# A change to a kernel

A Trainium2 kernel in raw Bass. Each change is traced through the code before it is run; then its result is given, and at the end why.

## The inputs

From the reference program:

~~~python
kernel_name = 'mk_decoder_preln_d1_seqx_r8_495d3c'
~~~

The reference program's inputs, by name, type and shape:

~~~text
x: float32 [4, 256, 256]
ctx_512: float32 [4, 256, 64]
L0_attn_Wqkv: float32 [768, 256]
L0_attn_Wout: float32 [256, 256]
L0_xattn_Wq: float32 [64, 64]
L0_xattn_Wk: float32 [64, 64]
L0_xattn_gamma_raw: float32 []
L0_ffn_gate_w: float32 [256, 64]
L0_ffn_bias: float32 [64]
L0_ffn_w_gate: float32 [64, 256, 96]
L0_ffn_w_up: float32 [64, 256, 96]
L0_ffn_w_down: float32 [64, 96, 256]
L0_ffn_ws_gate: float32 [256, 96]
L0_ffn_ws_up: float32 [256, 96]
L0_ffn_ws_down: float32 [96, 256]
~~~

## The kernel

This version passes the check below. Parts that the changes do not touch are left out, as marked.

~~~python
from contextlib import ExitStack
import numpy as np
import concourse.bass as bass
from concourse import mybir
F32 = mybir.dt.float32
BF16 = mybir.dt.bfloat16
I32 = mybir.dt.int32
ALU = mybir.AluOpType
ACT = mybir.ActivationFunctionType
AX = mybir.AxisListType.X
P = 128
B, S, E = 4, 256, 256
T = B * S
NT = T // P
TPB = S // P
H, D = 16, 16
# ... lines 17 to 19 left out
NE, KE, FF = 64, 6, 96
NG, KG = 8, 4
# ... lines 22 to 28 left out
GROUPS = ((0, 2), (2, 4), (4, 6), (6, 8))
NG2 = len(GROUPS)
RA = 8
RP = 22
ROW = E + NE
QR = P // 4
LONG, REST = QR, CAP - QR
TPG = 3
NTL = NSM * TPG
TOP = 8 * T
# ... lines 39 to 47 stand in the diff
NQ = TPG
NS = NTL - NQ
WARM_IN, WARM = 10, 12
EPS = 1e-5
NEG = -1e30
TERMS_Q = (0, 0, 0, 1, 1, 2)
TERMS_K = (0, 1, 2, 0, 1, 0)
KT = len(TERMS_Q) * D
HPC = P // D
STEPS = [(step[:-1] if step[0] not in "FGK" else step[0], int(step[-1] if step[0] not in "FGK" else step[1:])) for step in """
    A1a0 X00 X10 A1b0 X20 A1a1 F12 A1c0 A2a0 X21 A1b1 A2b0 F4 A1c1 A2c0 F8 X30 A2d0 MT0 A1a2 A2a1 F4 A1d0 F12 X31 A1b2
    A2b1 A1a3 A1d1 F5 U00 U10 F4 A2c1 F2 U20 U30 A2d1 A1c2 A2a2 U40 R0 F4 A2b2 U50 F1 A2c2 A1d2 A1b3 MS0 F5 A2d2 F7 MT1
# ... lines 60 to 66 stand in the diff
T_UNITS = [("T", 1, 0), ("T", 0, 0), ("T", 0, 1), ("T", 1, 1), ("T", 0, 2), ("T", 0, 3)]
AREAS = {"gen": [], "proj": [], "unit": [], "out": []}
# ... lines 69 to 79 stand in the diff
        AREAS["out"] += [(0, _b - 1), (1, _b - 1)]
    if _st[0] == "U":
        _n = int(_st[1])
        AREAS["unit"] += [(T_UNITS[_n], _b - 1)] * (_b >= 1) + [(S_UNITS[_n], _b)] * (_b < B)
AREAS["unit"] += [("sg", 0), ("sg", 1)]
AREAS["gen"] += [("turned", NG2 - 1), ("slots", 0)]
LOGITS = [("out" if ("D3b", n) in BESIDE else "gen", ("lg", n)) for n in range(NG2)]
def nth(area, name):
    return AREAS[area].index(name)
def decoder_kernel(nc, x, cosT, sinT, ctxT, wxT, wqkvT, woT, gamma, gate_w, bias, w_gu, w_dn, ws_gu, ws_dn, out):
    token_dram = nc.dram_tensor("token_rows", [T + 1, ROW], F32, kind="Internal").ap()
    z_dram = nc.dram_tensor("expert_rows", [T * 8, E], F32, kind="Internal").ap()
    with ExitStack() as ctx:
# ... lines 93 to 96 left out
        def sem(name):
            return ctx.enter_context(nc.semaphore(name))
        res = sb("res", [P, NT, E])
        rows = sb("rows", [P, NT, ROW])
        x3 = rows[:, :, 0:E]
        share = rows[:, :, E:ROW]
        x3T = sb("x3T", [P, 2, T])
        adj = sb("adj", [P, NT, S])
        ring = sb("ring", [P, RA, 2, 2, 2, FF])
        ring_dn = sb("ring_dn", [P, RA, 2, E])
        identf = sb("identf", [P, P])
# ... lines 108 to 120 left out
        mv = sb("mv", [P, 3, TPB, 2])
        st6 = sb("st6", [P, TPB, 6])
        rstd = sb("rstd", [P, 3, TPB])
        srs = sb("srs", [P, TPB])
        gam = sb("gam", [P, 4])
        blank = sb("blank", [P, ROW])
        zero = blank[:, 0:E]
        cexp = sb("cexp", [P, 2])
        shift = sb("shift", [P, 3, TPB])
        grow = sb("grow", [P, TPB])
# ... lines 131 to 146 left out
        AT = "attention"
# ... lines 148 to 159 left out
        wo = cut(AT, 2, E)
        masks, masksT = cut(AT, P, dt=BF16), cut(AT, P, dt=BF16)
        sel = cut(AT, H, dt=BF16)
        late = ring[:, RA - 6:].rearrange("p r e c g f -> p (r e c g f)")[:, 0:H * S].bitcast(BF16).rearrange("p (a h s) -> p a h s", a=2, h=H)
# ... lines 164 to 173 left out
        onT = cut(AT, 2, S)
        rec = cut(AT, TPB, H)
        mix = otok
# ... lines 177 to 228 left out
        unit = pb("unit", [P, 2, 1024])
        proj = pb("proj", [P, 1024])
        gen = pb("gen", [P, 512])
# ... lines 232 to 238 left out
        table_out = sem("table_out")
        z_zeroed = sem("z_zeroed")
        ring_in = [sem(f"ring_in{i}") for i in range(RP)]
        gathered = [sem(f"gathered{i}") for i in range(NTL)]
        scattered = [sem(f"scattered{i}") for i in range(NY)]
        z_in = [sem(f"z_in{i}") for i in range(NZ)]
        out_done = [sem(f"out_done{i}") for i in range(NZ)]
        dve_step, act_step, pool_step = sem("dve_step"), sem("act_step"), sem("pool_step")
        full = {a: sem(f"{a}_full") for a in AREAS}
        free = {"gen": sem("gen_free"), "proj": sem("proj_free"), "out": sem("out_free"),
                "unit": [sem("unit_free0"), sem("unit_free1")]}
        ident_ready, pads_ready, const_ready, order_ready, pick_ready, moe_pads = (
            sem(n) for n in ("ident_ready", "pads_ready", "const_ready", "order_ready", "pick_ready", "moe_pads"))
# ... lines 252 to 257 stand in the diff
        x3_ready = sem("x3_ready")
        code_ready, share_ready, slots_ready = sem("code_ready"), sem("share_ready"), sem("slots_ready")
        sh_act = sem("sh_act")
        index_ready, weight_ready = sem("index_ready"), sem("weight_ready")
        xt_full, xt_free, gu_full, act_ready, hid_ready, ht_full, ht_free, y_full, y_free = (
            sem(n) for n in ("xt_full", "xt_free", "gu_full", "act_ready", "hid_ready", "ht_full", "ht_free",
                             "y_full", "y_free"))
        fin_ready, count_ready, hot_ready, last_full = (
            sem(n) for n in ("fin_ready", "count_ready", "hot_ready", "last_full"))
        def filled(eng, area, name):
            eng.wait_ge(full[area], nth(area, name) + 1)
        def emptied(eng, area, name):
            n = nth(area, name)
            if area == "unit":
                eng.wait_ge(free["unit"][n % 2], n // 2 + 1)
            else:
                eng.wait_ge(free[area], n + 1)
        def unit_free(name):
            return free["unit"][nth("unit", name) % 2]
        def unit_at(name):
            return unit[:, nth("unit", name) % 2, :]
        def gate_up_weights(p):
            s = p % RP
            if s < RA:
                return ring[:, s].rearrange("p e c g f -> p e c (g f)")
            return ring2[:, s - RA, 0:8 * FF].rearrange("p (e c n) -> p e c n", e=2, c=2)
        def down_weights(p):
            s = p % RP
            return ring_dn[:, s] if s < RA else ring2[:, s - RA, 8 * FF:].rearrange("p (e n) -> p e n", e=2)
        def probs_at(key):
# ... lines 288 to 295 stand in the diff
        block = ctx.enter_context(nc.Block())
        @block.sync
        def _(sp):
            xv = x.rearrange("(t p) e -> p t e", p=P)
            sp.dma_start(ctxs[0:DC, :], ctxT).then_inc(ctx_in, 16)
            sp.dma_start(wx[0:DC, :, 0:DC], wxT.rearrange("a k n -> k a n")).then_inc(ctx_in, 16)
            sp.dma_start(res[:, 0:TPB, :], xv[:, 0:TPB, :]).then_inc(x_in[0], 16)
            sp.dma_start(wqkv, wqkvT.rearrange("(c p) n -> p c n", p=P)).then_inc(wqkv_in, 16)
            sp.dma_start(cosb, cosT).then_inc(rope_in, 16)
            sp.dma_start(sinb, sinT).then_inc(rope_in, 16)
            sp.dma_start(gam[:, 0:1], gamma.to_broadcast((P, 1))).then_inc(gamma_in, 16)
            for b in range(1, B):
                sp.dma_start(res[:, TPB * b:TPB * b + TPB, :], xv[:, TPB * b:TPB * b + TPB, :]).then_inc(x_in[b], 16)
            sp.dma_start(wo, woT.rearrange("(c p) n -> p c n", p=P)).then_inc(wo_in, 16)
            sp.dma_start(gatew[:, :, :], gate_w.rearrange("(c p) n -> p c n", p=P)).then_inc(moe_in, 16)
            sp.dma_start(wsgu[:, :, :], ws_gu.rearrange("(c p) n -> p c n", p=P)).then_inc(moe_in, 16)
            sp.dma_start(wsdn[:, :], ws_dn).then_inc(moe_in, 16)
            sp.dma_start(biasb[:, :], bias.to_broadcast((P, NE))).then_inc(moe_in, 16)
            def ring_fill(p):
                sp.dma_start(gate_up_weights(p).rearrange("p e c n -> p (e c n)"), w_gu[p]).then_inc(ring_in[p % RP], 16)
                sp.dma_start(down_weights(p)[0:FF].rearrange("p e n -> p (e n)"), w_dn[p]).then_inc(ring_in[p % RP], 16)
            def stack(b, j):
                sp.wait_ge((part0, part1, part2)[j], b + 1)
                for a, dst, terms in ((0, qst, TERMS_Q), (1, kst, TERMS_K)):
                    src = parts[b % 2][:, j, 2 * a:2 * a + 2, :].rearrange("p c s -> p (c s)")
                    for n, term in enumerate(terms):
# ... lines 322 to 328 stand in the diff
                        filled(sp, "unit", (T_UNITS[-1], b - 3))
                    for j in range(3):
                        stack(b, j)
                    if b == B - 1:
                        sp.wait_ge(zero_ready, 1)
                        sp.dma_start(token_dram[T:T + 1], blank[0:1, :]).then_inc(table_out, 16)
# ... lines 335 to 348 stand in the diff
                ring_fill(p + RP)
            for s in range(NY):
                sp.wait_ge(scattered[s], 16 * len(range(s, NS, NY)))
            zv = z_dram.rearrange("(t p k) n -> t p k n", p=P, k=8)
            ov = out.rearrange("(t p) e -> t p e", p=P)
            def rows_in(i):
                t, cols = PIECES[i]
                sp.dma_start(zin[:, i % NZ, :, cols], zv[t, :, 0:KE, cols]).then_inc(z_in[i % NZ], 16)
            for i in range(NZ):
                rows_in(i)
            for i, (t, cols) in enumerate(PIECES):
                sp.wait_ge(fin_ready, i + 1)
# ... lines 361 to 366 left out
        def _(pe):
            mm = nc.tensor.matmul
            def claim(area, name):
                n = nth(area, name)
                if area == "unit":
                    if n >= 2:
                        pe.wait_ge(free["unit"][n % 2], n // 2)
                elif n >= 1:
                    pe.wait_ge(free[area], n)
            def context_projection(m):
                area, name, to = (("proj", ("QT", 0), proj), ("unit", ("KT", 0), unit_at(("KT", 0))))[m]
# ... lines 378 to 384 left out
            def similarity(u):
# ... lines 386 to 388 left out
                to = unit_at(("sim", u))
# ... lines 390 to 418 left out
            def s_unit(b, key):
# ... lines 420 to 422 left out
                for j in range(1024 // n):
                    h = 1024 // n * u + j
                    area = unit_at((key, b))[:, j * n:(j + 1) * n]
# ... lines 426 to 428 left out
            def t_unit(b, key):
# ... lines 430 to 432 left out
                for j in range(1024 // w):
                    h = 1024 // w * u + j
                    area = unit_at((key, b))[:, j * w:(j + 1) * w]
# ... lines 436 to 464 left out
            def units(n):
                def step(b):
# ... lines 467 to 470 left out
                    if b >= 1:
                        t_unit(b - 1, T_UNITS[n])
                    if b < B:
                        s_unit(b, S_UNITS[n])
                    if b >= 1 and n >= 3:
                        pv(b - 1, n - 3)
                return step
            def last_outputs(b):
# ... lines 479 to 490 stand in the diff
                for t in range(TPB):
                    for hg in range(4):
                        last = nc.tensor.transpose(proj[:, (4 * t + hg) * P:(4 * t + hg + 1) * P], oT[:, hg, t * P:(t + 1) * P], identf[:, :])
                last.then_inc(full["proj"], 1)
            def heads_by_dim(b):
                claim("gen", ("onT", b))
                emptied(pe, "proj", ("otok", b))
                for c in range(2):
                    for t in range(TPB):
                        last = nc.tensor.transpose(gen[:, (2 * c + t) * P:(2 * c + t + 1) * P], otok[:, t, c * P:(c + 1) * P], identf[:, :])
                last.then_inc(full["gen"], 1)
            def project_out(b):
                claim("gen", ("att", b))
                emptied(pe, "gen", ("onT", b))
                pe.wait_ge(wo_in, 16)
# ... lines 506 to 515 stand in the diff
                last.then_inc(full["gen"], 1)
            def router(b):
                area, to = LOGITS[b][0], outp if ("D3b", b) in BESIDE else gen
                claim(*LOGITS[b])
                emptied(pe, "gen", ("x3T", b))
                pe.wait_ge(moe_in, 64)
                for t in range(TPB):
                    for c in range(2):
                        g = TPB * b + t
                        last = mm(to[:, t * NE:(t + 1) * NE], x3T[:, c, g * P:(g + 1) * P], gatew[:, c, :], start=(c == 0), stop=(c == 1))
                last.then_inc(full[area], 1)
# ... lines 527 to 533 left out
            def turn_codes(n):
                claim("gen", ("turned", n))
                pe.wait_ge(code_ready, n + 1)
                for t in range(*GROUPS[n]):
                    at, to = NE * (n < NG2 - 1 and t >= HALF), (t - GROUPS[n][0]) * P
                    last = mm(gen[at:at + NE, to:to + P], code[:, t, :], identf[:, :], start=True, stop=True, tile_position=(0, at))
                last.then_inc(full["gen"], 1)
            def slots_by_tile():
                claim("gen", ("slots", 0))
                pe.wait_ge(slots_ready, 2)
                for q in range(4):
                    to = gen[QR * q:QR * q + QR, 0:NTL].rearrange("p (g k) -> p g k", k=TPG)
# ... lines 546 to 631 left out
            for t in range(NT):
                to = tail_area[t][:, 0:E]
# ... lines 634 to 639 left out
        def _(sc):
            steps = [0]
            act_fn = nc.scalar.activation
# ... lines 643 to 649 left out
            def similarity(u):
                of = unit_at(("sim", u))
                for h in range(2):
                    if u == 0 and h == 0:
                        sc.wait_ge(sim_first, 1)
                    else:
                        filled(sc, "unit", ("sim", u))
                    t = 4 * u + TPB * h
                    nc.scalar.copy(simS[:, t:t + TPB, :].rearrange("p t s -> p (t s)"), of[:, TPB * S * h:TPB * S * (h + 1)]).then_inc(sim_ready, 1)
            def gates(u):
                if u == 0:
                    sc.wait_ge(gamma_in, 16)
                    act_fn(gam[:, 1:2], gam[:, 0:1], ACT.Sigmoid).then_inc(gamma_sig, 1)
                act_fn(adj[:, 4 * u:4 * u + 4, :].rearrange("p t s -> p (t s)"), unit_at(("sim", u)), ACT.Sigmoid,
# ... lines 664 to 670 stand in the diff
            def rows_of(b):
                return res[:, TPB * b:TPB * b + TPB, :]
            def norm1(b):
                if b >= 2:
                    filled(sc, "gen", ("xnT", b - 2))
                spread(xn[:, b % 2], rows_of(b), "ln1", b).then_inc(xn_ready, 1)
# ... lines 677 to 687 stand in the diff
                nc.scalar.copy(xnT[:, b % 2].rearrange("p c s -> p (c s)"), gen[:, :]).then_inc(free["gen"], 1)
            def values(b):
                filled(sc, "gen", ("v", b))
                if b == 0:
                    sc.wait_ge(vaug_ready, 1)
                if b >= 3:
                    filled(sc, "out", (1, b - 3))
                nc.scalar.copy(vaug[:, b % 3, :, :, 0:D], gen[:, :].rearrange("p (t h d) -> p t h d", t=TPB, h=H)).then_inc(free["gen"], 1)
            def first_part(b):
                sc.wait_ge(roped, b + 1)
                if b >= 2:
                    sc.wait_ge(stack_in[b - 2], 16 * 2 * len(TERMS_Q))
# ... lines 700 to 734 left out
            def scores(b):
                if b == 0:
                    filled(sc, "gen", ("v", B - 1))
                area, of = LOGITS[b][0], outp if ("D3b", b) in BESIDE else gen
                filled(sc, *LOGITS[b])
                act_fn(score[:, TPB * b:TPB * b + TPB, :], of[:, 0:TPB * NE].rearrange("p (t e) -> p t e", t=TPB), ACT.Sigmoid).then_inc(free[area], 1)
            def copy_codes(n):
                filled(sc, "gen", ("turned", n))
                t0, t1 = GROUPS[n]
                if n == NG2 - 1:
                    ins = act_fn(late_codes[0:NE, LISTED:], gen[0:NE, 0:TPB * P], ACT.Copy, scale=-1.0)
                for at, u0, u1 in ((0, t0, min(t1, HALF)), (NE, max(t0, HALF), t1)) if n < NG2 - 1 else ():
                    if u0 < u1:
                        ins = act_fn(early[at:at + NE, (u0 % HALF) * P:(u0 % HALF + u1 - u0) * P],
                                     gen[at:at + NE, (u0 - t0) * P:(u1 - t0) * P], ACT.Copy, scale=-1.0)
                ins.then_inc(free["gen"], 1)
            def shared_silu(n):
                filled(sc, "unit", ("sg", n))
                act_fn(ssh[0:FF, n * 512:(n + 1) * 512], unit_at(("sg", n))[0:FF, 0:512], ACT.Silu).then_inc(sh_act, 1)
            run = {"X0": lambda b: copy_queries(), "X2": similarity, "X3": gates,
                   "A1a": norm1, "D2": mixing, "N": moe_input, "A1b": norm_dims, "A1d": values, "A2b": first_part, "A2d": second_part, "ME": last_outputs,
                   "D1d": output_dims, "D3a": x3_dims, "D3b": scores, "P": copy_codes, **{f"U{n}": exponentials(n) for n in range(6)}}
            for stage, b in STEPS:
# ... lines 758 to 763 stand in the diff
            for m in range(NB + 3):
                if 0 <= m - 1 < NB:
                    n = m - 1
                    k = len(BUNDLES[n])
                    sc.wait_ge(gu_full, n + 1)
                    if n >= 2:
                        sc.wait_ge(hid_ready, n - 1)
                    gates = unit[:, 1, (n % 2) * 512:(n % 2) * 512 + k * E].rearrange("p (j w) -> p j w", j=k)
                    act_fn(act[:, n % 2, 0:k, :], gates[:, :, 0:FF], ACT.Silu).then_inc(act_ready, 1)
                if 0 <= m - 3 < NB:
                    n = m - 3
                    sc.wait_ge(y_full, n + 1)
# ... lines 776 to 784 left out
        def _(gp):
            steps = [0]
            def link(ins):
                steps[0] += 1
                ins.then_inc(pool_step, 1)
                gp.wait_ge(pool_step, steps[0])
            pool = nc.gpsimd
            link(pool.memset(cexp[:, 0:1], -0.5))
            link(pool.memset(identf[:, :], 0.0))
            pool.affine_select(out=identf[:, :], in_=identf[:, :], compare_op=ALU.not_equal, fill=1.0,
                               base=0, pattern=[[-1, P]], channel_multiplier=1).then_inc(ident_ready, 1)
            gp.wait_ge(ident_ready, 1)
# ... lines 797 to 802 stand in the diff
                pool.tensor_scalar(nmean[:, :], mv[:, k, :, 0], -1.0, None, ALU.mult)
                link(pool.tensor_scalar(srs[:, :], mv[:, k, :, 1], EPS, None, ALU.add))
                link(pool.tensor_tensor(rstd[:, k, :], srs[:, :], cexp[:, 0:1].broadcast_to((P, TPB)), ALU.pow))
                if kind == "ln2":
                    link(pool.tensor_scalar(rstd[:, k, :], rstd[:, k, :], gam[:, 2:3], None, ALU.mult))
                    link(pool.tensor_scalar(grow[:, :], rstd[:, k, :], 1.0, None, ALU.add))
                pool.tensor_tensor(shift[:, k, :], nmean[:, :], rstd[:, k, :], ALU.mult).then_inc(norm_ready, 1)
                gp.wait_ge(norm_ready, n + 1)
            def constants():
                link(pool.memset(vaug.rearrange("p a t h d -> p (a t h d)"), 0.0))
                pool.memset(vaug[:, :, :, :, D:D + 1].rearrange("p a t h o -> p (a t h) o"), 1.0).then_inc(vaug_ready, 1)
                gp.wait_ge(vaug_ready, 1)
# ... lines 815 to 823 left out
                for j in range(3):
                    end = pool.affine_select(out=sel, in_=sel, compare_op=ALU.not_equal, fill=1.0, base=-16 * j,
# ... lines 826 to 835 left out
            def moe_constants():
                link(pool.memset(owner[:, :, :], 1.0))
                for k, step, size, first in ((0, QR, QR, 0), (1, QR, QR, P), (2, REST, REST, 0)):
                    of = owner[:, k, :]
# ... lines 840 to 877 left out
                pool.memset(cand[:, :, NE:], 3 * NEG).then_inc(pick_ready, 1)
            last_token = gp.to_reg(T)
            last_row = gp.to_reg(T * 8 - 1)
            run = {"V": routing_constants, "A1a": lambda b: inverse_root("ln1", b), "A2a": times_sin, "A2b": rope_sum, "A2c": first_rest, "A2d": third_part,
                   "D1e": lambda b: inverse_root("ln2", b), "D2": lambda b: inverse_root("ln3", b)}
            for stage, b in STEPS:
                if (stage, b) == ("X0", 0):
                    constants()
                if stage in run:
                    run[stage](b)
            gp.wait_ge(spread_ready, B)
            pool.iota(count, pattern=[[1, T]], base=0, channel_multiplier=0, allow_small_or_imprecise_dtypes=True).then_inc(count_ready, 1)
            link(pool.memset(xgX.rearrange("p g v c s -> p (g v c s)"), 0.0))
            filled(gp, "gen", ("att", B - 1))
            pool.memset(hidX, 0.0).then_inc(moe_pads, 1)
            def gather(i):
                pool.indirect_dma_start(out=xg[:, i, :], out_offset=None, in_=token_dram,
                                        in_offset=bass.IndirectOffsetOnAxis(ap=slot_from[:, i:i + 1], axis=0),
                                        bounds_check=last_token, oob_is_err=False).then_inc(gathered[i], 16)
            def scatter(i):
                gp.wait_ge(y_free, i + 1)
                pool.indirect_dma_start(out=z_dram, out_offset=bass.IndirectOffsetOnAxis(ap=slot_row[:, i:i + 1], axis=0),
                                        in_=y_at(i), in_offset=None, bounds_check=last_row,
                                        oob_is_err=False).then_inc(scattered[i % NY], 16)
            gp.wait_ge(index_ready, 1)
            gp.wait_ge(table_out, 16 * (B + 1))
            for i in range(LEAD):
                gather(i)
            gp.wait_ge(z_zeroed, 16 * NT)
# ... lines 907 to 911 left out
        def _(ve):
            steps = [0]
            v = nc.vector
            def mark(ins):
                steps[0] += 1
                ins.then_inc(dve_step, 1)
                return steps[0]
            def need(n):
                ve.wait_ge(dve_step, n)
            def link(ins):
                need(mark(ins))
            def adjacency():
                rounds = (TOPA - 1) // 8
                col = (TOPA - 1) % 8
                for t in range(0, NT, 2):
# ... lines 927 to 940 left out
                    for i in range(2):
                        need(last[i])
                        ins = v.scalar_tensor_tensor(adj[:, t + i, :], simS[:, t + i, :], best[:, i, col:col + 1], adj[:, t + i, :], ALU.is_ge, ALU.mult)
                        if i == 0:
                            end = mark(ins)
# ... lines 946 to 956 left out
            def stats(kind, b, src):
                k = int(kind[2]) - 1
                if NORMS.index((kind, b)):
                    ve.wait_ge(var_ready, NORMS.index((kind, b)))
                ends = [mark(v.bn_stats(st6[:, t, :], src[:, t, :])) for t in range(TPB)]
                if kind == "ln1" and b:
                    ve.wait_ge(xn_ready, b)
                if kind == "ln3" and b:
                    ve.wait_ge(x3_ready, b)
                for t in range(TPB):
                    need(ends[t])
                    ins = v.bn_aggr(mv[:, k, t, :], st6[:, t, :])
                ins.then_inc(var_ready, 1)
# ... lines 970 to 977 left out
            def rows_of(b):
                return res[:, TPB * b:TPB * b + TPB, :]
            def adj_of(b):
                return adj[:, TPB * b:TPB * b + TPB, :]
# ... lines 982 to 984 left out
            def rope_products(b):
# ... lines 986 to 990 left out
                ins = v.stream_shuffle(qks.rearrange("p m s -> p (m s)"), proj[:, :], [i ^ HPC for i in range(32)])
                if b == 0:
                    done = mark(ins)
                else:
                    ins.then_inc(shuffled, 1)
                v.tensor_tensor(qkc, pv, cosb.unsqueeze(1).broadcast_to((P, 4, S)), ALU.mult).then_inc(free["proj"], 1)
# ... lines 997 to 1018 left out
                    v.tensor_copy(nmT, genb[:, 0:S]).then_inc(free["gen"], 1)
            def maxima(i):
                def step(b):
                    if b == B:
                        return
                    key = S_UNITS[i]
                    _, t, u = key
                    n = P * (t + 1)
                    c = 1024 // n
                    filled(ve, "unit", (key, b))
                    v.tensor_reduce(nmax[:, t, c * u:c * u + c], unit_at((key, b)).rearrange("p (h k) -> p h k", k=n), axis=AX,
                                    op=ALU.max, negate=True).then_inc(unit_free((key, b)), 1)
                return step
            def shift_parts(b):
                if b == B:
                    return
                emptied(ve, "unit", (S_UNITS[-1], b))
                emptied(ve, "unit", (S_UNITS[-2], b))
                if b >= 1:
                    filled(ve, "gen", ("mT", b - 1))
                link(v.tensor_copy(nmp[:, :, 0:H], nmax))
                link(v.tensor_tensor(nmr, nmax, nmp[:, :, 0:H], ALU.subtract))
# ... lines 1041 to 1048 stand in the diff
                link(v.reciprocal(rec, ov[:, :, :, D]))
                if b >= 1:
# ... lines 1051 to 1069 stand in the diff
                ts = slice(t0, t1)
                gs = slice(t0 * NG, t1 * NG)
                if n == 0:
                    ve.wait_ge(stack_in[B - 1], 16 * 2 * len(TERMS_Q))
                    filled(ve, "gen", ("v", B - 1))
                    ve.wait_ge(pick_ready, 1)
                emptied(ve, *LOGITS[n])
                done = mark(v.tensor_tensor(sbias[:, ts], score[:, ts], biasb[:, :].unsqueeze(1).broadcast_to((P, nt, NE)), ALU.add))
# ... lines 1078 to 1100 left out
                done = mark(v.tensor_tensor(gsum[:, ts, 0:NG], tg(hi3), tg(lo3), ALU.add))
                yield
                need(done)
                for t in range(t0, t1):
                    done = mark(v.max(gtop[:, t, :], gsum[:, t, 0:NG]))
                    yield
                need(done)
                done = mark(v.tensor_copy(gpick[:, ts, 0:KG], gtop[:, ts, 0:KG]))
                yield
                need(done)
                for t in range(t0, t1):
                    done = mark(v.match_replace(gout[:, t, :], gpick[:, t, :], gsum[:, t, :], -NEG))
                    yield
                need(done)
                done = mark(v.tensor_scalar(gpen[:, ts], gout[:, ts, 0:NG], -NEG / 10, NEG, ALU.is_lt, ALU.mult))
                yield
                need(done)
                done = mark(v.tensor_tensor(cand[:, ts, 0:NE].rearrange("p t (g j) -> p t g j", g=NG),
# ... lines 1119 to 1122 left out
                for t in range(t0, t1):
                    done = mark(v.max(etop[:, t, :], cand[:, t, 0:NE]))
                    yield
                need(done)
                done = mark(v.tensor_copy(epick[:, ts, 0:KE], etop[:, ts, 0:KE]))
                yield
                need(done)
                for t in range(t0, t1):
                    done = mark(v.match_replace(eout[:, t, :], epick[:, t, :], cand[:, t, :], -NEG))
                    yield
                need(done)
                done = mark(v.tensor_scalar(chosen[:, ts], eout[:, ts, 0:NE], -NEG / 10, None, ALU.is_ge))
# ... lines 1135 to 1145 left out
                for t in range(t0, t1):
                    ins = v.scalar_tensor_tensor(code[:, t, :], rank[:, t, :], code0[:, t:t + 1], chosen[:, t, :], ALU.subtract, ALU.mult)
# ... lines 1148 to 1151 left out
                done = mark(v.reciprocal(wsum[:, ts], wsum[:, ts]))
# ... lines 1153 to 1185 left out
                v.tensor_scalar(slot_row[:, :], gen[:, 0:NTL], -1.0, float(TOP), ALU.mult, ALU.add).then_inc(free["gen"], 1)
# ... lines 1187 to 1192 left out
            def route_next(n):
# ... lines 1194 to 1197 left out
            def shared_hidden(n):
                ve.wait_ge(sh_act, n + 1)
                cols = slice(n * 512, (n + 1) * 512)
                v.tensor_tensor(hsh[0:FF, cols], ssh[0:FF, cols], unit_at(("sg", n))[0:FF, 512:1024], ALU.mult).then_inc(unit_free(("sg", n)), 1)
            def slot_weights(g):
                for i in range(TPG * g, TPG * g + TPG):
                    ve.wait_ge(gathered[i], 16)
                own = xg[:, TPG * g:TPG * g + TPG, E + EPG * g:E + EPG * g + EPG]
                need(mark(v.tensor_tensor(wpick, own, owner[:, :, :], ALU.mult)))
                v.reduce_sum(wslot[:, TPG * g:TPG * g + TPG], wpick, axis=AX).then_inc(weight_ready, 1)
                ve.wait_ge(weight_ready, g + 1)
            def one_hot(q):
                if q == 0:
                    ve.wait_ge(count_ready, 1)
                v.tensor_scalar(hot[:, q, :], count, slot_token[:, q:q + 1], None, ALU.is_equal).then_inc(hot_ready, 1)
# ... lines 1213 to 1219 stand in the diff
                if stage == "G":
                    route_some(b)
                if stage == "D1a":
                    while at_tile[0] < TPB * (b + 1):
                        fill(1)
                if stage in run:
                    run[stage](b)
# ... lines 1227 to 1232 left out
            for m in range(NB + 3):
                if m < NB:
# ... lines 1235 to 1241 left out
                    for j, i in enumerate(BUNDLES[m]):
                        src = unit[:, 0, at + j * E:at + (j + 1) * E]
                        if kinds[j] == 2:
                            for u in range(2):
                                half = slice(REST * u, REST * u + REST)
                                ins = v.tensor_copy(xgX[:, (i // TPG) % 2, u].rearrange("p c (q s) -> p (c q) s", q=4)[:, :, half],
                                                    src.rearrange("p (a s) -> p a s", s=QR)[:, :, half])
                        elif 2 in kinds or len(kinds) == 1:
                            ins = v.tensor_copy(xgT[:, m % 2, j].rearrange("p c s -> p (c s)"), src)
                        elif j == 1:
                            ins = v.tensor_copy(xgT[:, m % 2].rearrange("p j c s -> p (j c s)"), unit[:, 0, at:at + 2 * E])
# ... lines 1253 to 1261 left out
                if 0 <= m - 2 < NB:
# ... lines 1263 to 1267 left out
                    for j, i in enumerate(BUNDLES[n]):
                        src = outp[0:FF, j * P:(j + 1) * P]
                        if kinds[j] == 2:
                            for u in range(2):
                                half = slice(REST * u, REST * u + REST)
                                ins = v.tensor_copy(hidX[0:FF, (i // TPG) % 2, u].rearrange("p (q s) -> p q s", s=QR)[:, :, half],
                                                    src.rearrange("p (q s) -> p q s", s=QR)[:, :, half])
                        elif 2 in kinds or len(kinds) == 1:
                            ins = v.tensor_copy(hidT[0:FF, n % 2, j], src)
                        elif j == 1:
                            ins = v.tensor_copy(hidT[0:FF, n % 2].rearrange("p j s -> p (j s)"), outp[0:FF, 0:2 * P])
# ... lines 1279 to 1285 left out
            for i, (t, cols) in enumerate(PIECES):
# ... lines 1287 to 1290 left out
                half = mark(v.tensor_tensor(z[:, 0:3, cols], z[:, 0:3, cols], z[:, 3:6, cols], ALU.add))
# ... lines 1292 to 1304 left out
def kernel(x, ctx_512, L0_attn_Wqkv, L0_attn_Wout, L0_xattn_Wq, L0_xattn_Wk, L0_xattn_gamma_raw, L0_ffn_gate_w, L0_ffn_bias,
# ... lines 1306 to 1314 left out
    ins = {
        "x": a(x).reshape(T, E),
        "cosT": cos, "sinT": sin,
        "ctxT": a(ctx_512).reshape(T, DC).T,
        "wxT": _np.stack([a(L0_xattn_Wq).T, a(L0_xattn_Wk).T]),
        "wqkvT": _np.concatenate([w.reshape(HPC, 2, D, E).transpose(1, 2, 0, 3).reshape(E, E) for w in wqk] + [a(L0_attn_Wqkv)[2 * E:]]).T,
# ... lines 1321 to 1331 left out
    for name, arr in ins.items():
        arr = _np.ascontiguousarray(arr)
        arrays[f"in_{name}"] = arr
        args.append(nc.dram_tensor(f"in_{name}", arr.shape, _mybir.dt.from_np(arr.dtype), kind="ExternalInput").ap())
    args.append(nc.dram_tensor("out_0", (T, E), _mybir.dt.float32, kind="ExternalOutput").ap())
# ... lines 1337 to 1339 left out
~~~

## The check

Each version is built for the chip and then run in the instruction-level simulator with its race detector on. The run must end, and the outputs must be finite and agree with the reference within bounds. A version can fail by a data race, a semaphore race, a deadlock, NaN or inf, wrong values, a read of memory that it has not written, or a refusal by the build. The simulator fills memory that was never written with NaN and refuses most reads of bytes that still belong to an earlier tile.

## Change 1, to the kernel above

~~~diff
--- before.py
+++ after.py
@@ -39,9 +39,9 @@
 BUNDLES = [(0,), (1,)] + [(i, i + 1) for i in range(2, NTL - 2, 2)] + [(NTL - 2,), (NTL - 1,)]
 NB = len(BUNDLES)
 HOME = [n for n, tiles in enumerate(BUNDLES) for _ in tiles]
-NY = 18
+NY = 12
 NZ = 8
-LEAD = 12
+LEAD = 16
 HALF = 3
 LISTED = 2 * CAP
 PIECES = [(t, slice(0, E)) for t in range(NT - 1)] + [(NT - 1, slice(0, E // 2)), (NT - 1, slice(E // 2, E))]
@@ -60,7 +60,7 @@
     F11 A1c3 U01 D1a0 A2a3 U11 ME0 F3 U21 F7 U31 F1 D1a1 U41 F6 U51 F5 MS1 A2b3 A1d3 A2c3 ME1 F1 MT2 F5 D1b0 D1c0 U02 F7
     D1d0 U12 A2d3 D1e0 U22 F5 U32 D20 U42 F1 D1a2 U52 F1 MS2 V0 F1 ME2 MT3 D1b1 F5 D1c1 N0 D3a0 F6 D3b0 G9 U03 D1d1 G7 U13
     F1 D1e1 G7 U23 G4 U33 D21 U43 F1 G5 G2 P0 U53 MS3 G5 N1 D3a1 ME3 MT4 D1b2 F4 D3b1 D1c2 R1 G1 U04 F3 G13 D1d2
-    F1 U14 G2 U24 F3 D1e2 G16 U34 G5 F5 P1 U44 D22 U54 ME4 D1b3 F12 D1c3 D1a3 N2 D3a2 D1d3 R2 D3b2 G10 D1e3 G8 D23 N3 G14 P2 K9 D3a3 D3b3
+    F1 U14 G2 U24 F3 D1e2 G5 U34 D22 G11 F5 P1 U44 N2 F7 U54 D3a2 ME4 D3b2 D1b3 F5 D1c3 D1a3 D1d3 R2 G14 D1e3 G2 D23 N3 G16 D3a3 D3b3 P2
     R3 MS4
 """.split()]
 S_UNITS = [("S", 0, 0), ("S", 0, 1), ("S", 1, 0), ("S", 1, 1), ("S", 1, 2), ("S", 1, 3)]
@@ -69,11 +69,12 @@
 USES = {"A1b": ("gen", "xnT"), "A1d": ("gen", "v"), "D1a": ("gen", "aT"), "D1d": ("gen", "onT"), "D1e": ("gen", "att"),
         "D3a": ("gen", "x3T"), "D3b": ("gen", "lg"), "X0": ("proj", "QT"), "X1": ("unit", "KT"), "X2": ("unit", "sim"), "A1c": ("proj", "qk"), "D1b": ("proj", "otok"),
         "P": ("gen", "turned")}
-BESIDE = (("D3b", B - 2), ("D3b", B - 1))
+BESIDE = (("D3b", B - 1),)
+LATE = B - 2
 NORMS = []
 for _st, _b in STEPS:
     if _st in USES:
-        AREAS["out" if (_st, _b) in BESIDE else USES[_st][0]].append((USES[_st][1], _b))
+        AREAS["out" if (_st, _b) in BESIDE else "unit" if (_st, _b) == ("D1a", B - 1) else USES[_st][0]].append((USES[_st][1], _b))
     NORMS += {"A1a": [("ln1", _b)], "D1e": [("ln2", _b)], "D2": [("ln3", _b)]}.get(_st, [])
     if _st == "MT" and _b >= 1:
         AREAS["gen"] += [("mT", _b - 1)]
@@ -252,6 +253,8 @@
         zero_ready, ones_ready = sem("zero_ready"), sem("ones_ready")
         gamma_sig, gamma_ready, vaug_ready = sem("gamma_sig"), sem("gamma_ready"), sem("vaug_ready")
         var_ready, norm_ready, spread_ready = sem("var_ready"), sem("norm_ready"), sem("spread_ready")
+        norm_late, x3_last, att_half, mix_scaled = sem("norm_late"), sem("x3_last"), sem("att_half"), sem("mix_scaled")
+        var_late, root_ready = sem("var_late"), sem("root_ready")
         xn_ready, shuffled, sin_done, roped, part0, rest_ready, part1, part2 = (
             sem(n) for n in ("xn_ready", "shuffled", "sin_done", "roped", "part0", "rest_ready", "part1", "part2"))
         shift_ready, sim_first, sim_ready, adj_row = (sem(n) for n in ("shift_ready", "sim_first", "sim_ready", "adj_row"))
@@ -288,8 +291,19 @@
             return prob[:, T_UNITS.index(key), :]
         def y_at(i):
             return ymain[:, i % NY, :] if i % NY < 8 else yrest[:, i % NY - 8, :]
+        def x3_made(eng, b):
+            if b < B - 1:
+                eng.wait_ge(x3_ready, b + 1)
+            else:
+                eng.wait_ge(x3_last, 1)
+        def normed(eng, kind, b):
+            n = NORMS.index((kind, b)) + 1
+            if kind != "ln1" and b >= LATE:
+                eng.wait_ge(norm_late, n - NORMS.index(("ln2", LATE)))
+            else:
+                eng.wait_ge(norm_ready, n)
         def table_rows(eng, b):
-            eng.wait_ge(x3_ready, b + 1)
+            x3_made(eng, b)
             eng.wait_ge(share_ready, b + 1)
             to = token_dram[b * S:(b + 1) * S].rearrange("(t p) w -> p t w", p=P)
             eng.dma_start(to, rows[:, TPB * b:TPB * b + TPB, :]).then_inc(table_out, 16)
@@ -322,7 +336,9 @@
                         if term == j:
                             to = dst[b % 3][n * D:(n + 1) * D].rearrange("p (g c) s -> p g (c s)", c=2)
                             sp.dma_start(to, src).then_inc(stack_in[b], 16)
-            later = {("A2d", 1): range(0, 1), ("A2d", 2): range(1, RA - 6), ("D3a", 1): range(RA - 6, RA + 5), ("D3a", 3): range(RA + 5, RP)}
+            def fills(*pairs):
+                for p in pairs:
+                    ring_fill(p)
             for stage, b in STEPS:
                 if stage == "A2d":
                     if b >= 3:
@@ -335,14 +351,22 @@
                         zv = z_dram.rearrange("(t p k) n -> t p k n", p=P, k=8)
                         for t in range(NT):
                             sp.dma_start(zv[t, :, 0:KE, :], zero[:, :].unsqueeze(1).broadcast_to((P, KE, E))).then_inc(z_zeroed, 16)
-                if (stage, b) == ("D3a", 1):
+                if (stage, b) in (("A2d", 1), ("A2d", 2)):
+                    ring_fill(b - 1)
+                if (stage, b) == ("U5", 2):
+                    filled(sp, "unit", (T_UNITS[-1], 1))
+                    fills(RA, RA + 1, RA + 2)
+                if (stage, b) == ("U5", 3):
                     filled(sp, "unit", (T_UNITS[-1], 2))
+                    fills(*range(RA - 6, RA))
+                if (stage, b) == ("D1b", 3):
+                    filled(sp, "out", (1, 3))
                     sp.wait_ge(adj_row, B)
-                if (stage, b) == ("D3a", B - 1):
+                    fills(RA + 3, RA + 4, *range(RA + 6, RP))
+                if (stage, b) == ("D1e", 3):
                     filled(sp, "gen", ("att", B - 1))
-                for p in later.get((stage, b), ()):
-                    ring_fill(p)
-                if stage == "P":
+                    fills(RA + 5)
+                if stage == "P" and b < LATE:
                     table_rows(sp, b)
             for p in range(NP - RP):
                 sp.wait_ge(y_full, HOME[TPG * (p // PPG) + TPG - 1] + 1)
@@ -479,12 +503,13 @@
                 if b >= 1:
                     pv(b - 1, 3)
             def adjacency_turned(b):
-                claim("gen", ("aT", b))
+                area, to = ("unit", unit_at(("aT", b))) if b == B - 1 else ("gen", gen)
+                claim(area, ("aT", b))
                 pe.wait_ge(adj_row, b + 1)
                 for i in range(TPB):
                     for j in range(TPB):
-                        last = nc.tensor.transpose(gen[:, i * S + j * P:i * S + (j + 1) * P], adj[:, TPB * b + j, i * P:(i + 1) * P], identf[:, :])
-                last.then_inc(full["gen"], 1)
+                        last = nc.tensor.transpose(to[:, i * S + j * P:i * S + (j + 1) * P], adj[:, TPB * b + j, i * P:(i + 1) * P], identf[:, :])
+                last.then_inc(full[area], 1)
             def heads_by_token(b):
                 claim("proj", ("otok", b))
                 emptied(pe, "out", (1, b))
@@ -506,10 +531,12 @@
                 for t in range(TPB):
                     for c in range(2):
                         last = mm(gen[:, t * E:(t + 1) * E], onT[:, c, t * P:(t + 1) * P], wo[:, c, :], start=(c == 0), stop=(c == 1))
+                    if b == B - 1 and t == 0:
+                        last.then_inc(att_half, 1)
                 last.then_inc(full["gen"], 1)
             def transpose_x3(b):
                 claim("gen", ("x3T", b))
-                pe.wait_ge(x3_ready, b + 1)
+                x3_made(pe, b)
                 for c in range(2):
                     for t in range(TPB):
                         last = nc.tensor.transpose(gen[:, (2 * c + t) * P:(2 * c + t + 1) * P], x3[:, TPB * b + t, c * P:(c + 1) * P], identf[:, :])
@@ -664,7 +691,7 @@
                        scale=1.0 / (HC * (DC // HC) ** 0.5)).then_inc(unit_free(("sim", u)), 1)
             def spread(dst, src, kind, b):
                 k = int(kind[2]) - 1
-                sc.wait_ge(norm_ready, NORMS.index((kind, b)) + 1)
+                normed(sc, kind, b)
                 for t in range(TPB):
                     ins = act_fn(dst[:, t, :], src[:, t, :], ACT.Identity, bias=shift[:, k, t:t + 1], scale=rstd[:, k, t:t + 1])
                 return ins
@@ -677,11 +704,20 @@
             def mixing(b):
                 if b == 0:
                     sc.wait_ge(gamma_ready, 1)
-                sc.wait_ge(norm_ready, NORMS.index(("ln2", b)) + 1)
+                if b == B - 1:
+                    filled(sc, "gen", ("onT", b))
+                    emptied(sc, "unit", ("aT", b))
+                    sc.wait_ge(spread_ready, b)
+                    for t in range(TPB):
+                        act_fn(mix[:, t, :], adj[:, TPB * b + t, :], ACT.Copy, scale=gam[:, 3:4]).then_inc(mix_scaled, 1)
+                    return
+                normed(sc, "ln2", b)
                 for t in range(TPB):
                     ins = act_fn(mix[:, t, :], adj[:, TPB * b + t, :], ACT.Identity, bias=shift[:, 1, t:t + 1], scale=gam[:, 3:4])
                 ins.then_inc(spread_ready, 1)
             def moe_input(b):
+                if b == B - 1:
+                    return
                 spread(x3[:, TPB * b:TPB * b + TPB, :], rows_of(b), "ln3", b).then_inc(x3_ready, 1)
             def norm_dims(b):
                 filled(sc, "gen", ("xnT", b))
@@ -758,6 +794,7 @@
                 if stage in run:
                     run[stage](b)
             shared_silu(0)
+            table_rows(sc, LATE)
             table_rows(sc, B - 1)
             copy_codes(NG2 - 1)
             shared_silu(1)
@@ -797,6 +834,12 @@
             def inverse_root(kind, b):
                 n = NORMS.index((kind, b))
                 k = int(kind[2]) - 1
+                if kind != "ln1" and b >= LATE:
+                    late = n - NORMS.index(("ln2", LATE))
+                    gp.wait_ge(var_late, late + 1)
+                    gp.wait_ge({"ln2": spread_ready, "ln3": x3_ready}[kind], b)
+                    pool.tensor_tensor(rstd[:, k, :], srs[:, :], cexp[:, 0:1].broadcast_to((P, TPB)), ALU.pow).then_inc(root_ready, 1)
+                    return
                 gp.wait_ge(var_ready, n + 1)
                 if b >= 1:
                     gp.wait_ge({"ln1": xn_ready, "ln2": spread_ready, "ln3": x3_ready}[kind], b)
@@ -1041,8 +1084,9 @@
                 link(v.tensor_copy(nmp[:, :, H:2 * H], nmr))
                 v.tensor_tensor(nmp[:, :, 2 * H:3 * H], nmr, nmp[:, :, H:2 * H], ALU.subtract).then_inc(shift_ready, 1)
             def add_transposed(b):
-                filled(ve, "gen", ("aT", b))
-                v.tensor_tensor(adj_of(b), adj_of(b), gen[:, :].rearrange("p (t e) -> p t e", t=TPB), ALU.add).then_inc(free["gen"], 1)
+                area, of, done = ("unit", unit_at(("aT", b))[:, 0:512], unit_free(("aT", b))) if b == B - 1 else ("gen", gen[:, :], free["gen"])
+                filled(ve, area, ("aT", b))
+                v.tensor_tensor(adj_of(b), adj_of(b), of.rearrange("p (t e) -> p t e", t=TPB), ALU.add).then_inc(done, 1)
             def head_average(b):
                 filled(ve, "proj", ("otok", b))
                 ov = proj[:, :].rearrange("p (t h d) -> p t h d", t=TPB, d=32)
@@ -1051,19 +1095,88 @@
                     filled(ve, "gen", ("onT", b - 1))
                 v.tensor_tensor(otok.rearrange("p t (h d) -> p t h d", d=D), ov[:, :, :, 0:D],
                                 rec.unsqueeze(3).broadcast_to((P, TPB, H, D)), ALU.mult).then_inc(free["proj"], 1)
+            def variance_shifted(kind, b):
+                n = NORMS.index((kind, b))
+                k = int(kind[2]) - 1
+                ve.wait_ge(var_ready, n + 1)
+                if (kind, b) == ("ln2", LATE):
+                    ve.wait_ge(norm_ready, n)
+                v.tensor_scalar(srs[:, :], mv[:, k, :, 1], EPS, None, ALU.add).then_inc(var_late, 1)
+            def inverse_root(kind, b):
+                n = NORMS.index((kind, b)) - NORMS.index(("ln2", LATE))
+                k = int(kind[2]) - 1
+                ve.wait_ge(root_ready, n + 1)
+                if kind == "ln3":
+                    ve.wait_ge(x3_ready, b)
+                elif b == LATE:
+                    ve.wait_ge(spread_ready, b)
+                if kind == "ln2":
+                    need(mark(v.tensor_scalar(rstd[:, k, :], rstd[:, k, :], gam[:, 2:3], None, ALU.mult)))
+                    mark(v.tensor_scalar(grow[:, :], rstd[:, k, :], 1.0, None, ALU.add))
+                v.scalar_tensor_tensor(shift[:, k, :], mv[:, k, :, 0], -1.0, rstd[:, k, :], ALU.mult, ALU.mult).then_inc(norm_late, 1)
+                normed(ve, kind, b)
             def attention_residual(b):
-                filled(ve, "gen", ("att", b))
-                v.tensor_tensor(rows_of(b), rows_of(b), gen[:, :].rearrange("p (t e) -> p t e", t=TPB), ALU.add).then_inc(free["gen"], 1)
-                emptied(ve, "gen", ("att", b))
-                stats("ln2", b, rows_of(b))
+                if b < B - 1:
+                    filled(ve, "gen", ("att", b))
+                    v.tensor_tensor(rows_of(b), rows_of(b), gen[:, :].rearrange("p (t e) -> p t e", t=TPB), ALU.add).then_inc(free["gen"], 1)
+                    emptied(ve, "gen", ("att", b))
+                    stats("ln2", b, rows_of(b))
+                else:
+                    ve.wait_ge(var_ready, NORMS.index(("ln2", b)))
+                    ends = []
+                    for t in range(TPB):
+                        if t == 0:
+                            ve.wait_ge(att_half, 1)
+                        else:
+                            filled(ve, "gen", ("att", b))
+                        r = res[:, TPB * b + t, :]
+                        sum_ = v.tensor_tensor(r, r, gen[:, t * E:(t + 1) * E], ALU.add)
+                        if t == 0:
+                            need(mark(sum_))
+                        else:
+                            sum_.then_inc(free["gen"], 1)
+                            emptied(ve, "gen", ("att", b))
+                        ends.append(mark(v.bn_stats(st6[:, t, :], r)))
+                    for t in range(TPB):
+                        need(ends[t])
+                        ins = v.bn_aggr(mv[:, 1, t, :], st6[:, t, :])
+                    ins.then_inc(var_ready, 1)
+                if b >= LATE:
+                    variance_shifted("ln2", b)
             def mixing(b):
-                ve.wait_ge(norm_ready, NORMS.index(("ln2", b)) + 1)
-                ve.wait_ge(spread_ready, b + 1)
+                if b >= LATE:
+                    inverse_root("ln2", b)
+                normed(ve, "ln2", b)
+                if b < B - 1:
+                    ve.wait_ge(spread_ready, b + 1)
+                    for t in range(TPB):
+                        r = res[:, TPB * b + t, :]
+                        end = mark(v.scalar_tensor_tensor(r, r, grow[:, t:t + 1], mix[:, t, :], ALU.mult, ALU.add))
+                    need(end)
+                else:
+                    ends = []
+                    for t in range(TPB):
+                        r = res[:, TPB * b + t, :]
+                        ends.append(mark(v.tensor_scalar(r, r, grow[:, t:t + 1], shift[:, 1, t:t + 1], ALU.mult, ALU.add)))
+                    for t in range(TPB):
+                        r = res[:, TPB * b + t, :]
+                        ve.wait_ge(mix_scaled, t + 1)
+                        need(ends[t])
+                        end = mark(v.tensor_tensor(r, r, mix[:, t, :], ALU.add))
+                    need(end)
+                stats("ln3", b, rows_of(b))
+                if b >= LATE:
+                    variance_shifted("ln3", b)
+            def moe_input(b):
+                if b >= LATE:
+                    inverse_root("ln3", b)
+                if b < B - 1:
+                    return
                 for t in range(TPB):
-                    r = res[:, TPB * b + t, :]
-                    end = mark(v.scalar_tensor_tensor(r, r, grow[:, t:t + 1], mix[:, t, :], ALU.mult, ALU.add))
-                need(end)
-                stats("ln3", b, rows_of(b))
+                    ins = v.tensor_scalar(x3[:, TPB * b + t, :], res[:, TPB * b + t, :], rstd[:, 2, t:t + 1], shift[:, 2, t:t + 1], ALU.mult, ALU.add)
+                    if t < TPB - 1:
+                        mark(ins)
+                ins.then_inc(x3_last, 1)
             def routing(n):
                 t0, t1 = GROUPS[n]
                 nt = t1 - t0
@@ -1213,7 +1326,7 @@
             pads()
             run = {"K": pick_some, "X1": lambda b: copy_keys(), "A1a": norm1_stats, "A2a": rope_products, "A2b": rope_sum, "A2c": first_rest, "A2d": third_part,
                    "MT": shifts_turned, "MS": shift_parts, "D1a": add_transposed, "D1c": head_average, "D1e": attention_residual,
-                   "D2": mixing, "R": route_next, **{f"U{n}": maxima(n) for n in range(6)}}
+                   "D2": mixing, "N": moe_input, "R": route_next, **{f"U{n}": maxima(n) for n in range(6)}}
             for stage, b in STEPS:
                 if stage == "F":
                     fill(b)
~~~

### Trace

1. The diff, hunk by hunk.
- Constants: `NY` 18 to 12, `LEAD` 12 to 16.
- `STEPS`: one line is reordered. `K9` goes, `D22`, `N2`, `D3a2`, `D3b2` move earlier, and `D1a3` moves behind `D1c3`.
- Areas: `BESIDE` keeps only `("D3b", 3)`, `LATE` = 2, and `("aT", 3)` moves from `gen` to `unit`.
- Semaphores: `norm_late`, `x3_last`, `att_half`, `mix_scaled`, `var_late`, `root_ready`.
- Helpers: `x3_made`, `normed`, and `table_rows` through `x3_made`.
- SP: ring fills at other steps; table rows only for b < 2.
- PE: `adjacency_turned(3)` into unit, `att_half` after the first half of att 3, `x3_made` before the transposes.
- ACT: `mixing(3)` scales `adj` into `mix` with `mix_scaled`; `moe_input(3)` is empty; `table_rows(sc, LATE)` is added.
- Pool: late roots do the `pow` only.
- DVE: `variance_shifted`, `inverse_root`, a split `attention_residual(3)`, a new `mixing(3)`, and `moe_input`.

2. Norm order. All four `A1a` steps precede `D1e2`, so NORMS has ln1 four times, ln2/ln3 of b = 0 and 1, then (ln2,2) = 8, (ln3,2) = 9, (ln2,3) = 10, (ln3,3) = 11. `norm_late` targets are 1, 2, 3, 4, and DVE increments it in `D2` 2, `N2`, `D2` 3, `N3`, in that order. `norm_ready` ends at 8, and `(kind, b) == ("ln2", LATE)` waits for n = 8. The numbers agree.

3. Can `srs` be overwritten while Pool still reads it? Writes happen in `variance_shifted` four times. Between each pair DVE passes `ve.wait_ge(root_ready, n + 1)`, which follows Pool's `pow`. The first write waits for `norm_ready` 8, behind Pool's last old-style root. Closed.

4. Are `rstd` and `shift` safe? Pool's `pow` for (ln2,3) waits for `var_late` 3 and `spread_ready` 3. ACT supplies 3 at `mixing(2)`. For (ln3,3) it waits for `x3_ready` 3, supplied by `moe_input(2)`. `shift[:, 1]` for b = 3 has no own wait, but DVE's `mixing(2)` already did `ve.wait_ge(spread_ready, b + 1)` = 3. `grow` is only marked, but `shift` follows it on DVE's strict FIFO and `normed(ve, ...)` waits for that later instruction.

5. x3 counts. `x3_ready` is now incremented for b = 0, 1, 2 only, so its maximum is 3. PE and `table_rows` go through `x3_made`, which uses `x3_last` 1 for b = 3; DVE's `stats("ln3", 3)` asks for 3. No printed waiter asks for 4.

6. `spread_ready` gets the same treatment. Before the change `mixing` incremented it once per b, reaching 4. Now `if b == B - 1:` runs two `act_fn(mix[:, t, :], ...)` with `.then_inc(mix_scaled, 1)` and `return`, so `ins.then_inc(spread_ready, 1)` runs for b = 0, 1, 2 only. The total is 3.
Waiters: ACT `sc.wait_ge(spread_ready, b)` = 3, met. DVE `b + 1` for b ≤ 2, at most 3, met. Pool's late root, at most 3, met. Pool after its steps loop: `gp.wait_ge(spread_ready, B)` = 4. The hunk in Pool's block touches only `inverse_root`, so this line stays. Could an omitted line give a fourth increment? In the passing version an increment elsewhere that could land before one DVE counted would upset the exact counts `b + 1` that DVE relied on before reading `mix`, and the diff adds none. The value stops at 3.

7. Consequence. Pool stops before `count_ready`, `moe_pads` and every `gather(i)`. DVE's `one_hot(0)` waits for `count_ready` 1, and `slot_weights` waits for `gathered[i]` 16. PE cannot transpose rows that were never gathered, `y_free` stays short, and SP's `scattered[s]` waits are never met. The hang is independent of timing.

8. Table rows. SP writes the blank row and b = 0, 1; ACT writes b = 2, 3. That is 5 × 16 = 80 = `16 * (B + 1)`. Count consistent, though Pool never gets to that wait.

9. Ring fills: {0}, {1}, {8, 9, 10}, {2..7}, {11, 12, 14..21}, {13}: 22 entries, each once, equal to `RP`. The aliases of `ring2` are in omitted lines and stay open.

10. `aT` 3 in unit. Unit entries before it: 1 KT, 2 sim, 6 for b = 0, 36 for b = 1..3, 6 for b = 4, so 51, and `aT` takes index 51, slot 1. `sg` takes 52 and 53, slots 0 and 1, where it had 51 and 52. The claims follow `nth`; how the MoE's first use of the fixed slots waits is left out.

11. `att_half`. PE increments it after t = 0 fills `gen[:, 0:256]`, then goes on into `gen[:, 256:512]`. `gen` is `[P, 512]` fp32, one 2 KiB bank. DVE may then run `v.tensor_tensor(r, r, gen[:, 0:E], ...)` while PE writes columns 256:512. By the Trainium skill's page "PSUM — Partial Sum Buffer", two engines in one bank and quadrant collide even on disjoint columns. Nothing orders this read against the t = 1 matmuls. The bytes are disjoint, so a detector going by bytes would stay silent, and one going by banks would report it before the hang.

12. Routing supply. PE's `P1` needs `code_ready` 2, and DVE has G steps 1 + 13 + 2 + 5 + 11 = 32 between `R1` and `P1`, where it had 37. The next DVE step needing newer PE work is `D1c3`, with no G between. The number of yields is partly in omitted lines, so whether 32 suffices is undecided; a shortfall would also be a deadlock.

13. `mix` in `mixing(3)`: it aliases `otok`, whose last reader is PE's `heads_by_dim(3)`. `filled(sc, "gen", ("onT", b))` covers that, and `emptied(sc, "unit", ("aT", b))` covers the final `adj`. DVE reads only after `mix_scaled` t + 1. Sound.

14. Weighing. The fourth `spread_ready` increment is gone while Pool still waits for 4, which is certain on every schedule. The shared bank of step 11 comes earlier in time but depends on overlap and on how bank conflicts are judged. The forecast is a hang, with a reported bank conflict as the chief alternative.

Verdict before the run: it deadlocks (chance of passing: 3 in 100).

### Result

The version failed with a data race.

~~~text
PsumBankConflict: PSUM bank conflict (core 0): DVE READ(gen) and the earlier PE WRITE(gen) both use PSUM bank 6, partitions 0-31, and nothing orders them: the earlier instruction is PE instruction #970 and engine DVE is only synchronized with PE instructions through #968.
Prior Instruction I-1435 :  PE Matmult out=[dt.float32@gen_set+256:[[512, 128], [1, 256]]] in=[dt.float32@arena_set+14592:[[31744, 128], [1, 256]], dt.float32@arena_set+30536:[[31744, 128], [1, 128]]] start_tensor_calc=False stop_tensor_calc=True tile_size=(128, 128) tile_position=(0, 0)  update:S[gen_full]++1
Current Instruction I-3526 : DVE TensorTensor wait:S[att_half]>=1 out=[dt.float32@res_set+1536:[[2048, 128], [1, 256]]] in=[dt.float32@res_set+1536:[[2048, 128], [1, 256]], dt.float32@gen_set:[[512, 128], [1, 256]]] op=AluOpType.add  update:S[dve_step]++1
~~~

## Trying a fix

Step 11 of the trace found this fault: DVE I-3526 waits only for att_half and reads gen columns 0:256, while PE I-1435 writes gen+256 in bank 6. DVE must wait for gen_full, which I-1435 increments. Step 6's missing fourth spread_ready increment is mended too: Pool has to wait for mix_scaled.

~~~diff
--- before.py
+++ after.py
@@ -254,5 +254,5 @@
         gamma_sig, gamma_ready, vaug_ready = sem("gamma_sig"), sem("gamma_ready"), sem("vaug_ready")
         var_ready, norm_ready, spread_ready = sem("var_ready"), sem("norm_ready"), sem("spread_ready")
-        norm_late, x3_last, att_half, mix_scaled = sem("norm_late"), sem("x3_last"), sem("att_half"), sem("mix_scaled")
+        norm_late, x3_last, mix_scaled = sem("norm_late"), sem("x3_last"), sem("mix_scaled")
         var_late, root_ready = sem("var_late"), sem("root_ready")
         xn_ready, shuffled, sin_done, roped, part0, rest_ready, part1, part2 = (
@@ -532,6 +532,4 @@
                     for c in range(2):
                         last = mm(gen[:, t * E:(t + 1) * E], onT[:, c, t * P:(t + 1) * P], wo[:, c, :], start=(c == 0), stop=(c == 1))
-                    if b == B - 1 and t == 0:
-                        last.then_inc(att_half, 1)
                 last.then_inc(full["gen"], 1)
             def transpose_x3(b):
@@ -929,5 +927,5 @@
                 if stage in run:
                     run[stage](b)
-            gp.wait_ge(spread_ready, B)
+            gp.wait_ge(mix_scaled, TPB)
             pool.iota(count, pattern=[[1, T]], base=0, channel_multiplier=0, allow_small_or_imprecise_dtypes=True).then_inc(count_ready, 1)
             link(pool.memset(xgX.rearrange("p g v c s -> p (g v c s)"), 0.0))
@@ -1125,9 +1123,6 @@
                     ve.wait_ge(var_ready, NORMS.index(("ln2", b)))
                     ends = []
+                    filled(ve, "gen", ("att", b))
                     for t in range(TPB):
-                        if t == 0:
-                            ve.wait_ge(att_half, 1)
-                        else:
-                            filled(ve, "gen", ("att", b))
                         r = res[:, TPB * b + t, :]
                         sum_ = v.tensor_tensor(r, r, gen[:, t * E:(t + 1) * E], ALU.add)
~~~

DVE now starts either half of the residual only after PE's last matmul of att 3, so the bank has one user. ACT increments mix_scaled twice, and TPB is 2, so Pool passes; its last root had already waited for var_late 4, behind DVE's mixing(3). Remaining risks are partly in lines left out: whether 32 G steps reach code_ready 2 before P1, the ring2 aliases of the early fills, and tail waits that count on x3_ready 4. Passing is somewhat more likely than not. Chance of passing: 64 in 100.

The patched version passed the check.

The run confirms that both waits together pass the check; neither hunk was tested alone, and the patched version was not run on a chip. The patch cures the bank conflict. It gives up `att_half` and the overlap of DVE's first half with PE's second. "DVE must wait for gen_full" is too strong: a separate bank for each half would also do. So is "Pool has to wait for mix_scaled": a fourth increment of `spread_ready` behind both copies in ACT's `mixing(3)` would also let Pool pass. The forecast's tail waits on `x3_ready` were a guess at left-out lines.

## Why change 1 failed

Accesses by two engines must be ordered per bank and quadrant, not per address: the message applies this, and the Trainium skill's page "PSUM — Partial Sum Buffer" states it. Before the change, DVE's `filled(ve, "gen", ("att", b))` stood ahead of its whole read.

The second fault has its own rule: a wait for at least a count can end only if the increments made add up to that count.

A chip could be harmed by the first: by that page overlapping accesses raise `PSUM_COLLISION`, the run ends with status 1004, and colliding reads mostly return wrong data. Whether these two would overlap in time is not run.

The trace in hindsight. Step 11 had the exact pair and bank. It left open how the detector judges: "a detector going by bytes would stay silent", while one going by banks would report it before the hang. The message shows that the check goes by banks, and the result counts the conflict as a data race. The message also asks only for missing order, so no overlap is needed, and step 14 is wrong for the check where it says that the conflict "depends on overlap".

Step 14 ranked the hang first as the certain fault. The printed code gives the order. Pool reaches `gp.wait_ge(spread_ready, B)` only after its root for ("ln3", 3), which needs `var_late` 4. DVE makes that increment after the `attention_residual(3)` read, so the conflict must come first.

Steps 6 and 7 stand on the printed lines: three increments of `spread_ready` against a wait for 4. That hang follows from the code but was not run. The patched version does not have it, since Pool waits there with `gp.wait_ge(mix_scaled, TPB)`.

Step 1 is wrong that `D1a3` moved behind `D1c3`; the old list already reads `D1c3 D1a3`. Step 12's open supply of 32 G steps is settled for the check by the patched version, whose `STEPS` is the same, and so are the `ring2` aliases that step 9 left open.

To carry over. When a change signals part of a PSUM result early, compare banks and quadrants of the released read with the writes still to come. With two faults found, use the waits to see which one the run must reach first.
